# A change to a kernel

A Trainium2 kernel in raw Bass for eight cores. Each change is traced through the code before it is run; then its result is given, and at the end why.

## The inputs

From the reference program:

~~~python
kernel_name = 'mk_prb_d1_jaxref_2048_3d7a72'
def setup_inputs(seed: int = 0):
    np.random.seed(seed)
    _w = jnp.asarray
    def _L0_attn_setup():
        import jax, jax.numpy as jnp
        import numpy as np
        EMBED_DIM = 2048
        NUM_HEADS = 16
        HEAD_DIM = EMBED_DIM // NUM_HEADS
        SCALE = HEAD_DIM ** (-0.5)
        NEG = -9000000000000000.0
        def _act_quant(x):
            s = 127.0 / jnp.clip(jnp.max(jnp.abs(x), axis=-1, keepdims=True), 1e-05)
            return jnp.clip(jnp.round(x * s), -128.0, 127.0) / s
        def _weight_quant(w):
            s = 1.0 / jnp.clip(jnp.mean(jnp.abs(w)), 1e-05)
            return jnp.clip(jnp.round(w * s), -1.0, 1.0) / s
        def _bitlinear(x, w):
            xq = x + jax.lax.stop_gradient(_act_quant(x) - x)
            wq = w + jax.lax.stop_gradient(_weight_quant(w) - w)
            return jnp.einsum('bnc,oc->bno', xq, wq)
        key = jax.random.key(seed)
        k1, k2, k3 = jax.random.split(key, 3)
        x = jax.random.normal(k1, (2, 2048, EMBED_DIM), dtype=jnp.float32)
        w_qkv = jax.random.normal(k2, (3 * EMBED_DIM, EMBED_DIM), dtype=jnp.float32) * EMBED_DIM ** (-0.5)
        w_proj = jax.random.normal(k3, (EMBED_DIM, EMBED_DIM), dtype=jnp.float32) * EMBED_DIM ** (-0.5)
        return {'x': x, 'w_qkv': w_qkv, 'w_proj': w_proj}
    _L0_attn_in = _L0_attn_setup()
    def _L0_ffn_setup():
        import jax, jax.numpy as jnp
        import numpy as np
        EPS_LN = 1e-05
        EPS_ACT = 1e-05
        EPS_W = 1e-08
        def _layer_norm(x):
            mu = jnp.mean(x, axis=-1, keepdims=True)
            xc = x - mu
            var = jnp.mean(xc * xc, axis=-1, keepdims=True)
            return xc * jax.lax.rsqrt(var + EPS_LN)
        def _activation_quant(x):
            scale = 127.0 / jnp.clip(jnp.max(jnp.abs(x), axis=-1, keepdims=True), EPS_ACT)
            return jnp.clip(jnp.round(x * scale), -128, 127) / scale
        def _weight_quant(w):
            scale = jnp.clip(jnp.mean(jnp.abs(w)), EPS_W)
            return jnp.clip(jnp.round(w / scale), -1, 1) * scale
        def _bitlinear(x, w, b):
            xn = _layer_norm(x)
            xq = _activation_quant(xn)
            wq = _weight_quant(w)
            return jnp.einsum('bsd,fd->bsf', xq, wq) + b
        key = jax.random.key(seed)
        k1, k2, k3, k4, k5 = jax.random.split(key, 5)
        d_model, d_ff = (2048, 8192)
        B, S = (4, 2048)
        x = jax.random.normal(k1, (B, S, d_model), dtype=jnp.float32)
        lim1 = 1.0 / np.sqrt(d_model)
        lim2 = 1.0 / np.sqrt(d_ff)
        w1 = jax.random.uniform(k2, (d_ff, d_model), jnp.float32, -lim1, lim1)
        b1 = jax.random.uniform(k3, (d_ff,), jnp.float32, -lim1, lim1)
        w2 = jax.random.uniform(k4, (d_model, d_ff), jnp.float32, -lim2, lim2)
        b2 = jax.random.uniform(k5, (d_model,), jnp.float32, -lim2, lim2)
        return {'x': x, 'w1': w1, 'b1': b1, 'w2': w2, 'b2': b2}
    _L0_ffn_in = _L0_ffn_setup()
    _d = {
        "L0_attn_x": _L0_attn_in["x"],
        "L0_attn_w_qkv": _L0_attn_in["w_qkv"],
        "L0_attn_w_proj": _L0_attn_in["w_proj"],
        "L0_ffn_w1": _L0_ffn_in["w1"],
        "L0_ffn_b1": _L0_ffn_in["b1"],
        "L0_ffn_w2": _L0_ffn_in["w2"],
        "L0_ffn_b2": _L0_ffn_in["b2"],
    }
    _x0 = _d["L0_attn_x"]
    _d["L0_attn_x"] = jax.random.normal(jax.random.fold_in(jax.random.key(seed), 1), (4, 2048, 2048), dtype=_x0.dtype)
    del _x0
    return _d
~~~

## The kernel

This version passes the check below. Parts that the changes do not touch are left out, as marked.

~~~python
import contextlib
import numpy as np
import ml_dtypes
import concourse.bass as bass
import concourse.mybir as mybir
from concourse.bass_utils import run_bass_kernel_spmd
F32 = mybir.dt.float32
BF16 = mybir.dt.bfloat16
I32 = mybir.dt.int32
AF = mybir.ActivationFunctionType
ALU = mybir.AluOpType
AX = mybir.AxisListType.X
P = 128
C = 2048
F = 8192
# ... lines 16 to 18 left out
CC = C // P
FC = F // P
NT = NOWN // P
NP = 8
NG = 8
# ... lines 24 to 31 left out
NSLOT = NG * 16
NA = 48
N1 = 64
NPJ = 16
N2 = 64
LASTUNIT = (3, 5, 9, 11, 19, 19)
class Sig:
    def __init__(self, nc, name, before, book):
        self.sem = nc.alloc_semaphore(name)
        self.n = 0
        self.before = before.get(name, {}) if before else None
        self.named = book.setdefault(name, {})
    def up(self, key=None, by=1):
        self.n += by
        if key is not None:
            self.named[key] = self.n
        return by
    def at(self, key):
        return 1 if self.before is None else self.before[key]
class Ring:
# ... lines 52 to 54 left out
    def sem(self, k):
        return self.sems[k % self.n]
    def full(self, k):
        return 16 * (k // self.n + 1)
def nblk(i):
    return 2 * i + 2
def slot_of(sg):
    g, s = divmod(sg, 16)
    return g, s // 8, ORDER[s % 8]
def fillers(s):
    return range(20 * s // 16, 20 * (s + 1) // 16)
def chunks(u):
    return range(32 * (u - 4) // 28, 32 * (u - 3) // 28) if u >= 4 else range(0)
# ... lines 68 to 73 stand in the diff
    x_all = nc.dram_tensor("x_all", [TALL, C], F32, kind="ExternalInput")
    wa = nc.dram_tensor("wa", [NA, P, 2048], F32, kind="ExternalInput")
    wp = nc.dram_tensor("wp", [NPJ, P, 2048], F32, kind="ExternalInput")
    w1 = nc.dram_tensor("w1", [N1, P, 2048], F32, kind="ExternalInput")
    w2 = nc.dram_tensor("w2", [N2, P, 2048], F32, kind="ExternalInput")
    b1 = nc.dram_tensor("b1", [P, F], F32, kind="ExternalInput")
    b2 = nc.dram_tensor("b2", [P, C], F32, kind="ExternalInput")
# ... lines 81 to 83 left out
    out = nc.dram_tensor("out", [NOWN, C], F32, kind="ExternalOutput")
    xf_d = nc.dram_tensor("xf_d", [NT, P, C], BF16, kind="Internal")
    o_d = nc.dram_tensor("o_d", [NOWN, C], BF16, kind="Internal")
    h_d = nc.dram_tensor("h_d", [NOWN, F], BF16, kind="Internal")
# ... lines 88 to 100 left out
    ones = const("ones", P, F32, 4)
# ... lines 102 to 115 left out
    wsc = const("wsc", 24, F32, 4)
    qs = const("qs", 8, F32, 4)
    dqv = const("dqv", 16, F32, 4)
    dq1 = const("dq1", 8, F32, 4)
    dqp = const("dqp", 8, F32, 4)
# ... lines 121 to 126 left out
    hsum = const("hsum", 128, F32, 4)
    hsq = const("hsq", 128, F32, 4)
# ... lines 129 to 131 left out
    def at(name, cols, dt, kb):
        return nc.alloc_sbuf_tensor_at(name, [P, cols], dt, offset=MAP + int(kb * KB))
    xqT = at("xqT", CC * TALL, BF16, 0)
# ... lines 135 to 146 left out
    xs = [at(f"xs{i}", C, F32, xkb[i]) for i in range(8)]
    xqb = [at(f"xqb{i}", C, BF16, 104 + 4 * i) for i in range(2)]
    yf = at("yf", C, F32, 112)
# ... lines 150 to 162 stand in the diff
    ar = [at(f"ar{i}", 512, F32, 176 + 2 * i) for i in range(4)]
    qb = [at(f"qb{i}", 2048, BF16, 184 + 4 * i) for i in range(2)]
# ... lines 165 to 174 stand in the diff
        xT = [st.enter_context(nc.psum_tensor(f"xT{i}", [P, 1024], BF16)) for i in range(6)]
    with contextlib.ExitStack() as st:
        st.enter_context(nc.psum_tensor("xT_again", [P, 3072], F32))
        bcp = st.enter_context(nc.psum_tensor("bcp", [P, 512], F32))
        scp = st.enter_context(nc.psum_tensor("scp", [P, 512], F32))
    with contextlib.ExitStack() as st:
# ... lines 181 to 183 left out
        ac = [st.enter_context(nc.psum_tensor(f"ac{i}", [P, 512], F32)) for i in range(2)]
    with contextlib.ExitStack() as st:
        bk = [st.enter_context(nc.psum_tensor(f"bk{i}", [P, 512], F32)) for i in range(8)]
    with contextlib.ExitStack() as st:
        st.enter_context(nc.psum_tensor("bk_again", [P, 2048], F32))
# ... lines 189 to 195 left out
    ld_xf = ring("ld_xf", 8)
    st_o = ring("st_o", 2)
    ld_b1 = ring("ld_b1", 2)
    ld_b2 = ring("ld_b2", 2)
    ld_o = ring("ld_o", 2)
    st_h = ring("st_h", 4)
# ... lines 202 to 209 left out
    v_small = sig("v_small")
# ... lines 211 to 213 left out
    v_tern = sig("v_tern")
# ... lines 215 to 217 left out
    v_z = sig("v_z")
    v_run = sig("v_run")
    v_qp = sig("v_qp")
    v_hq = sig("v_hq")
    v_acc = sig("v_acc")
    v_out = sig("v_out")
    a_sum = sig("a_sum")
# ... lines 225 to 227 left out
    a_o = sig("a_o")
    a_h = sig("a_h")
    a_sq = sig("a_sq")
# ... lines 231 to 237 left out
    p_sc = sig("p_sc")
    p_u = sig("p_u")
# ... lines 240 to 242 left out
    p_f = sig("p_f")
# ... lines 244 to 257 left out
    def piece_dst(n, lo, hi):
        if n < NA:
            return wq[n % 6][:, lo:hi]
        if n < NA + N1 + NPJ:
            f, k = divmod(n - NA, 4)
            return wr[f % 2][:, k * 2048 + lo:k * 2048 + hi]
        return w2q[(n - NA - N1 - NPJ) % 4][:, lo:hi]
    with nc.Block() as block:
        @block.sync
        def _(s):
# ... lines 268 to 270 left out
            for n in range(NA):
                if n == 0:
                    s.wait_ge(ld_x.sem(3), ld_x.full(3))
                if n >= 5:
                    s.wait_ge(a_sum.sem, a_sum.at(n - 5))
                dst = (ws + ss)[n % 5]
                s.dma_start(out=dst[:, :], in_=wa[n, :, :]).then_inc(ld_sum.sem(n), 16)
            def load_piece(n):
                if n < 3:
                    s.wait_ge(a_sum.sem, a_sum.at(45 + n))
                else:
                    s.wait_ge(v_tern.sem, v_tern.at((n - 3, 1)))
# ... lines 283 to 295 stand in the diff
            for b in range(2 * NT):
                s.wait_ge(st_hq.sem(b), st_hq.full(b))
                s.dma_start(out=hqT[2 + b // NT][b % NT][:, :], in_=hq_d[b, :, :]).then_inc(ld_hq.sem(b), 16)
                if b % 4 == 3:
                    load_piece(NA + 84 + b // 4)
            for n in range(NA + 88, NA + N1 + NPJ + N2):
                load_piece(n)
        @block.gpsimd
        def _(g):
# ... lines 305 to 317 left out
            def store_o(gr):
                g.wait_ge(a_o.sem, a_o.at(16 * gr + 15))
                g.dma_start(out=bass.AP(o_d, gr * 256, [[C, P], [P * C, NT], [1, 256]]),
                            in_=os_[gr % 2][:, :]).then_inc(st_o.sem(gr), 16)
            for n in range(N1 + NPJ + N2):
                if n < 2:
                    g.wait_ge(a_sum.sem, a_sum.at(43 + n))
# ... lines 325 to 333 stand in the diff
                g.dma_start(out=b1s[f % 2][:, :], in_=b1[:, f * 512:(f + 1) * 512]).then_inc(ld_b1.sem(f), 16)
# ... lines 335 to 348 stand in the diff
                g.wait_ge(a_h.sem, a_h.at(u))
                g.dma_start(out=h_d[t * P:(t + 1) * P, f * 512:(f + 1) * 512],
                            in_=hr[u % 4][:, :]).then_inc(st_h.sem(u), 16)
            g.wait_ge(a_sq.sem, a_sq.at(127))
# ... lines 353 to 355 left out
            def store_acc(u):
                g.wait_ge(v_acc.sem, v_acc.at(u))
                g.dma_start(out=acc_d[u, :, :], in_=ar[u % 4][:, :]).then_inc(st_acc.sem(u), 16)
# ... lines 359 to 366 left out
            def load_xr(k):
                o, t = divmod(k, NT)
# ... lines 369 to 376 left out
            def load_acc(k):
                if k >= 8:
                    g.wait_ge(st_out.sem(k - 8), st_out.full(k - 8))
                g.dma_start(out=ao[k % 8][:, :], in_=acc_d[k, :, :]).then_inc(ld_acc.sem(k), 16)
            def add_x(k):
                o = k // NT
                g.wait_ge(ld_xr.sem(k), ld_xr.full(k))
                g.wait_ge(ld_b2.sem(o), ld_b2.full(o))
                g.tensor_tensor(xr[k % 4][:, :], xr[k % 4][:, :], b2s[o % 2][:, :],
                                ALU.add).then_inc(g_xs.sem, g_xs.up(k))
                g.wait_ge(ld_acc.sem(k), ld_acc.full(k))
# ... lines 388 to 390 left out
            g.wait_ge(p_f.sem, p_f.at((19, 7)))
            for k in range(28, 32):
                g.wait_ge(st_acc.sem(k), st_acc.full(k))
            for b in range(14, 16):
                g.wait_ge(st_hq.sem(b), st_hq.full(b))
# ... lines 396 to 419 left out
            for t in range(NT):
                g.wait_ge(st_out.sem(24 + t), st_out.full(24 + t))
        @block.vector
        def _(v):
            def tern_half(n, h):
                lo, hi = h * 1024, (h + 1) * 1024
                if n < NA:
                    col = 0
                    if h == 0 and n >= 6:
                        v.wait_ge(p_u.sem, p_u.at((n // 6 - 1, LASTUNIT[n % 6])))
# ... lines 430 to 436 stand in the diff
                else:
                    col = 3
                    m = n - NA - N1 - NPJ
                    if h == 0 and m < 4:
                        v.wait_ge(p_f.sem, p_f.at((18, 7)))
                    elif h == 0 and m % 16 == 3:
                        v.wait_ge(p_f2.sem, p_f2.at(m // 16 * NT - 1))
                    elif h == 0:
                        v.wait_ge(p_w2.sem, p_w2.at(m - 4))
                if h == 0:
                    v.wait_ge(ld_w.sem(n), ld_w.full(n))
                near = wi[n % 3][:, lo:hi]
                v.tensor_scalar(near, ws[n % 3][:, lo:hi], wsc[:, 4 + col:5 + col], 1.0, ALU.mult,
                                ALU.min).then_inc(v_tern.sem, v_tern.up())
                v.wait_ge(v_tern.sem, v_tern.n)
                v.tensor_scalar(piece_dst(n, lo, hi), near, -1.0, None,
                                ALU.max).then_inc(v_tern.sem, v_tern.up((n, h)))
            def wscale_sum(col, lo, hi):
                v.wait_ge(a_sum.sem, a_sum.at(hi - 1))
                v.reduce_sum(wsc[:, 12 + col:13 + col], cs[:, lo:hi],
                             axis=AX).then_inc(v_small.sem, v_small.up(("wsum", col)))
            def wscale_fin(col, src, count, eps):
                v.wait_ge(p_sc.sem, p_sc.at(col))
                v.tensor_scalar(wsc[:, col:col + 1], src, 1.0 / count, eps, ALU.mult,
                                ALU.max).then_inc(v_small.sem, v_small.up())
                v.wait_ge(v_small.sem, v_small.n)
                v.reciprocal(wsc[:, 4 + col:5 + col], wsc[:, col:col + 1]).then_inc(
                    v_small.sem, v_small.up(("wsc", col)))
                v.wait_ge(v_small.sem, v_small.n)
            v.memset(kc[:, 0:1], MAGIC).then_inc(v_small.sem, v_small.up())
            v.memset(kc[:, 1:2], LNEPS).then_inc(v_small.sem, v_small.up("kc"))
            v.memset(ones[:, :], 1.0).then_inc(v_small.sem, v_small.up("ones"))
            def x_stats(p):
                for j in range(2):
                    t = 2 * p + j
                    v.wait_ge(ld_x.sem(t), ld_x.full(t))
# ... lines 473 to 568 left out
            v.tensor_tensor(wsc[:, 16:17], wsc[:, 0:1], wsc[:, 0:1], ALU.mult).then_inc(v_small.sem, v_small.up())
            v.wait_ge(v_small.sem, v_small.n)
            v.tensor_scalar(qs[:, 0:8], amq[:, 0:24:3], wsc[:, 16:17], SCALE, ALU.mult,
                            ALU.mult).then_inc(v_small.sem, v_small.up())
            v.tensor_scalar(dqv[:, 0:16:2], amq[:, 0:24:3], wsc[:, 0:1], None,
                            ALU.mult).then_inc(v_small.sem, v_small.up())
            v.tensor_scalar(dqv[:, 1:16:2], amq[:, 1:24:3], wsc[:, 0:1], None,
                            ALU.mult).then_inc(v_small.sem, v_small.up("dqv"))
            def k_evac(gr, j):
                hd, ch = (0, j) if j < 4 else (1, j - 6)
                v.wait_ge(p_u.sem, p_u.at((gr, j)))
                v.tensor_tensor(kT[2 * (gr % 2) + hd][:, ch * 512:(ch + 1) * 512], ac[(20 * gr + j) % 2][:, :],
                                bck[:, ch * 512:(ch + 1) * 512], ALU.mult).then_inc(v_k.sem, v_k.up((gr, j)))
            v.wait_ge(v_bck.sem, v_bck.n)
            v.wait_ge(v_small.sem, v_small.n)
            for n, evacs in ((0, ()), (1, (0, 1)), (2, (2, 3)), (3, (6, 7)), (4, (8, 9)), (5, ()), (6, ()),
                             (7, ()), (8, ()), (9, ())):
                tern_half(n, 0)
                tern_half(n, 1)
                for j in evacs:
                    k_evac(0, j)
            def pT_copy(sg, b):
                gr, hd, i = slot_of(sg)
                nb_ = min(8, nblk(i) - 8 * b) * P
                v.wait_ge(p_t.sem, p_t.at((sg, b)))
                if b == 0 and sg >= 2:
# ... lines 595 to 600 stand in the diff
                    pT_copy(sg - 2, 1)
                if sg < NSLOT:
                    gr, hd, i = slot_of(sg)
                    if sg == 80:
                        wscale_sum(1, NA, NA + N1)
# ... lines 606 to 611 stand in the diff
                    v.tensor_reduce(mx[:, sg % 2:sg % 2 + 1], sp_[:, 0:nblk(i) * P], op=ALU.max, axis=AX,
                                    negate=True).then_inc(v_nb.sem, v_nb.up())
                    v.wait_ge(v_nb.sem, v_nb.n)
                    v.tensor_tensor(nb[:, sg % 2:sg % 2 + 1], mx[:, sg % 2:sg % 2 + 1], qs[:, i:i + 1],
                                    ALU.mult).then_inc(v_nb.sem, v_nb.up(sg))
                if 1 <= sg <= NSLOT:
                    pT_copy(sg - 1, 0)
                    v.wait_ge(a_exp.sem, a_exp.at(sg - 1))
                    if sg >= 5:
                        v.wait_ge(a_o.sem, a_o.at(sg - 5))
                    v.reciprocal(rinv[:, (sg - 1) % 4:(sg - 1) % 4 + 1],
                                 rsum[:, (sg - 1) % 4:(sg - 1) % 4 + 1]).then_inc(v_nb.sem, v_nb.up(("ri", sg - 1)))
                if g < 7:
# ... lines 625 to 661 stand in the diff
                                apply_absolute_value=True).then_inc(v_small.sem, v_small.up())
                v.wait_ge(v_small.sem, v_small.n)
                v.tensor_scalar(qst[:, 8 + q:9 + q], qst[:, q:q + 1], ACTEPS, 1.0 / 127.0, ALU.max,
                                ALU.mult).then_inc(v_small.sem, v_small.up())
                v.wait_ge(v_small.sem, v_small.n)
                v.reciprocal(qst[:, 16 + q:17 + q], qst[:, 8 + q:9 + q]).then_inc(
                    v_small.sem, v_small.up(("qp", q)))
            def qp_quant(q):
                v.wait_ge(a_qy.sem, a_qy.at(q))
                if q >= 2:
# ... lines 672 to 688 stand in the diff
            v.tensor_reduce(hst[:, 0:8], bass.AP(rmx, 0, [[NT * 512, P], [512, NT], [1, 512]]), op=ALU.max,
                            axis=AX).then_inc(v_small.sem, v_small.up())
            v.tensor_reduce(hst[:, 8:16], bass.AP(rmn, 0, [[NT * 512, P], [512, NT], [1, 512]]), op=ALU.min,
                            axis=AX).then_inc(v_small.sem, v_small.up())
            v.wait_ge(a_sq.sem, a_sq.at(127))
            v.tensor_reduce(hst[:, 16:24], bass.AP(hsum, 0, [[128, P], [16, NT], [1, 16]]), op=ALU.add,
                            axis=AX).then_inc(v_small.sem, v_small.up())
            v.tensor_reduce(hst[:, 24:32], bass.AP(hsq, 0, [[128, P], [16, NT], [1, 16]]), op=ALU.add,
                            axis=AX).then_inc(v_small.sem, v_small.up())
            v.wait_ge(v_small.sem, v_small.n)
            v.tensor_scalar(hst[:, 16:24], hst[:, 16:24], 1.0 / F, None, ALU.mult).then_inc(
                v_small.sem, v_small.up())
            v.wait_ge(v_small.sem, v_small.n)
            v.tensor_tensor(hst[:, 32:40], hst[:, 16:24], hst[:, 16:24], ALU.mult).then_inc(
                v_small.sem, v_small.up())
            v.wait_ge(v_small.sem, v_small.n)
            v.scalar_tensor_tensor(hst[:, 40:48], hst[:, 24:32], 1.0 / F, hst[:, 32:40], ALU.mult,
# ... lines 706 to 719 left out
            v.tensor_tensor(hst[:, 96:104], hst[:, 80:88], hst[:, 88:96], ALU.mult).then_inc(
                v_small.sem, v_small.up())
            v.wait_ge(v_small.sem, v_small.n)
            v.tensor_scalar(hst[:, 104:112], hst[:, 96:104], ACTEPS, 1.0 / 127.0, ALU.max, ALU.mult).then_inc(
# ... lines 724 to 727 left out
            v.tensor_tensor(hst[:, 112:120], hst[:, 0:8], hst[:, 88:96], ALU.mult).then_inc(
                v_small.sem, v_small.up())
            v.wait_ge(v_small.sem, v_small.n)
            v.scalar_tensor_tensor(hst[:, 120:128], hst[:, 16:24], -1.0, hst[:, 112:120], ALU.mult,
                                   ALU.mult).then_inc(v_small.sem, v_small.up("hab"))
            v.tensor_scalar(dq2[:, 0:8], hst[:, 104:112], wsc[:, 3:4], None, ALU.mult).then_inc(
                v_small.sem, v_small.up("dq2"))
            v.tensor_scalar(dqp[:, 0:8], qst[:, 8:16], wsc[:, 2:3], None, ALU.mult).then_inc(
                v_small.sem, v_small.up("dqp"))
            v.wait_ge(v_small.sem, v_small.n)
            def hq_quant(c):
# ... lines 739 to 741 left out
                v.tensor_scalar(qq[c % 2][:, :], qy[c % 2][:, :], MAGIC, MAGIC, ALU.add,
                                ALU.subtract).then_inc(v_hq.sem, v_hq.up(c))
            def acc_evac(u):
                o, t = divmod(u, NT)
# ... lines 746 to 752 stand in the diff
                for c in chunks(u):
                    hq_quant(c)
                tern_half(NA + 4 * (17 + o) + t // 2, t % 2)
# ... lines 756 to 758 left out
            def out_evac(o):
                for t in range(NT):
# ... lines 761 to 763 left out
                    v.scalar_tensor_tensor(ao[t][:, :], bk[t][:, :], dq2[:, t:t + 1], ao[t][:, :],
                                           ALU.mult, ALU.add).then_inc(v_out.sem, v_out.up(k))
            for m in range(4, N2):
                if m >= 16 and m % 16 == 3:
                    out_evac(m // 16 - 1)
                tern_half(NA + N1 + NPJ + m, 0)
                tern_half(NA + N1 + NPJ + m, 1)
            out_evac(3)
        @block.scalar
        def _(a):
            def piece_sum(n, buf, sem, full):
                a.wait_ge(sem, full)
                a.activation(buf[:, :], buf[:, :], AF.Abs,
                             accum_out=cs[:, n:n + 1]).then_inc(a_sum.sem, a_sum.up(n))
            def sum_a(n):
                piece_sum(n, (ws + ss)[n % 5], ld_sum.sem(n), ld_sum.full(n))
            def sum_b(n):
                piece_sum(NA + n, ss[n % 2], ld_sum2.sem(n), ld_sum2.full(n))
            def x_center(p):
                a.wait_ge(v_small.sem, v_small.at(("xst", p)))
                a.activation(sds[:, 3 * p:3 * p + 2], mv[:, 4 * p + 1:4 * p + 4:2], AF.Sqrt, bias=kc[:, 1:2],
                             scale=1.0).then_inc(a_x.sem, a_x.up())
                a.activation(sds[:, 3 * p + 2:3 * p + 3], ve[:, 3 * p + 2:3 * p + 3], AF.Sqrt, bias=kc[:, 1:2],
                             scale=1.0).then_inc(a_x.sem, a_x.up())
                for j in range(2):
                    t = 2 * p + j
                    a.activation(xs[t % 8][:, :], xs[t % 8][:, :], AF.Identity, bias=nm[:, t:t + 1],
                                 scale=1.0).then_inc(a_x.sem, a_x.up(("xc", t)))
            def x_scaled(p):
# ... lines 793 to 795 left out
                a.activation(yf[:, :], xs[2 * p % 8][:, :], AF.Identity, bias=kc[:, 0:1],
                             scale=ya[:, 3 * p + 2:3 * p + 3]).then_inc(a_x.sem, a_x.up(("yf", p)))
                a.wait_ge(a_x.sem, a_x.n)
                for j in range(2):
                    t = 2 * p + j
                    a.activation(xs[t % 8][:, :], xs[t % 8][:, :], AF.Identity, bias=kc[:, 0:1],
                                 scale=ya[:, 3 * p + j:3 * p + j + 1]).then_inc(a_x.sem, a_x.up(("y", t)))
# ... lines 803 to 813 left out
            for n in range(4 * NP, NA):
                sum_a(n)
            def qv_evac(gr, j):
                u = 20 * gr + j
                a.wait_ge(p_u.sem, p_u.at((gr, j)))
                if j < 12:
                    hd, ch = (0, j - 4) if j < 6 else (1, j - 10)
                    a.activation(qT[2 * (gr % 2) + hd][:, ch * 512:(ch + 1) * 512], ac[u % 2][:, :], AF.Copy,
                                 scale=1.0).then_inc(a_qv.sem, a_qv.up((gr, j)))
                else:
                    for e in range(2):
                        t = 2 * (j - 12) + e
                        a.activation(vv[gr % 2][:, t * 256:(t + 1) * 256], ac[u % 2][:, e * 256:(e + 1) * 256],
                                     AF.Copy, scale=dqv[:, t:t + 1]).then_inc(a_qv.sem, a_qv.up((gr, j)))
            a.wait_ge(v_small.sem, v_small.at("dqv"))
            for n, j in enumerate((4, 5, 10, 11, 12, 13, 14, 15, 16, 17, 18, 19)):
# ... lines 830 to 835 stand in the diff
                    gr, hd, i = slot_of(sg)
                    a.wait_ge(v_nb.sem, v_nb.at(sg))
# ... lines 838 to 841 left out
                    a.activation(pr[sg % 2][:, 0:nblk(i) * P], sp_[:, 0:nblk(i) * P], AF.Exp,
                                 bias=nb[:, sg % 2:sg % 2 + 1], scale=qs[:, i:i + 1],
                                 accum_out=rsum[:, sg % 4:sg % 4 + 1]).then_inc(a_exp.sem, a_exp.up(sg))
                if sg >= 2:
# ... lines 846 to 848 left out
                    a.wait_ge(v_nb.sem, v_nb.at(("ri", so)))
                    if so % 16 == 0 and gr >= 2:
# ... lines 851 to 892 stand in the diff
            def load_h(c):
                q, t = part_of(c)
# ... lines 895 to 900 left out
            def h_scaled(c):
# ... lines 902 to 907 left out
                else:
                    a.wait_ge(ld_h.sem(c // 2), ld_h.full(c // 2))
                    src = ql[c // 2 % 2]
                a.activation(qy[c % 2][:, :], src[:, :], AF.Identity, bias=hst[:, 120 + t:121 + t],
                             scale=hst[:, 112 + t:113 + t]).then_inc(a_hy.sem, a_hy.up(c))
            for q in range(4):
                a.wait_ge(st_h.sem(124 + q), st_h.full(124 + q))
# ... lines 915 to 918 left out
            a.activation(hst[:, 56:64], hst[:, 48:56], AF.Sqrt, bias=kc[:, 1:2], scale=1.0).then_inc(
# ... lines 920 to 923 left out
            for c in range(32):
# ... lines 925 to 932 left out
                for hh in range(2):
                    a.wait_ge(p_hT.sem, p_hT.at((c, hh)))
                    dst = hqT[q][t] if q < 2 else qb[c // 2 % 2]
                    a.activation(dst[:, hh * 1024:(hh + 1) * 1024], bt[2 * (c % 2) + hh][:, :], AF.Copy,
                                 scale=1.0).then_inc(a_hT.sem, a_hT.up((c, hh)))
# ... lines 938 to 940 left out
        def _(te):
            te.wait_ge(ld_const.sem, ld_const.at("all"))
            te.wait_ge(v_small.sem, v_small.at("ones"))
# ... lines 944 to 966 left out
            te.wait_ge(v_small.sem, v_small.at(("wsum", 0)))
# ... lines 968 to 971 left out
            def acc_free(u):
                gr, j = divmod(u, 20)
                if j < 4 or 6 <= j < 10:
                    te.wait_ge(v_k.sem, v_k.at((gr, j)))
                else:
                    te.wait_ge(a_qv.sem, a_qv.at((gr, j)))
            def unit(gr, j):
                u = 20 * gr + j
                acc = ac[u % 2]
# ... lines 981 to 1037 left out
            def attn_v(sg):
# ... lines 1039 to 1043 left out
                if sg >= 1:
                    te.wait_ge(a_o.sem, a_o.at(sg - 1))
                for q in range(n):
                    m = te.matmul(op[:, 0:P], pT[sg % 2][:, q * P:(q + 1) * P],
# ... lines 1048 to 1053 stand in the diff
                    acc_free(118)
                    te.wait_ge(v_small.sem, v_small.at(("wsum", 1)))
# ... lines 1056 to 1061 stand in the diff
                    probs_t(sg - 1, 0)
                if sg >= 2:
                    attn_v(sg - 2)
# ... lines 1065 to 1081 stand in the diff
                    te.wait_ge(a_xp.sem, a_xp.at((q - 1, 1)))
                for hh in range(2):
                    for e in range(8):
                        m = te.transpose(bt[2 + hh][:, e * P:(e + 1) * P],
                                         qq[q % 2][:, (8 * hh + e) * P:(8 * hh + e + 1) * P], idb[:, :])
                    m.then_inc(p_xp.sem, p_xp.up((q, hh)))
            def hq_t(c):
                te.wait_ge(v_hq.sem, v_hq.at(c))
# ... lines 1090 to 1096 stand in the diff
                    for e in range(8):
# ... lines 1098 to 1123 stand in the diff
                    te.wait_ge(a_xp.sem, a_xp.at((t, 1)))
# ... lines 1125 to 1131 stand in the diff
                for c in chunks(u):
                    hq_t(c)
            for o in range(4):
                for k in range(16):
                    n = 16 * o + k
                    te.wait_ge(v_tern.sem, v_tern.at((NA + N1 + NPJ + n, 1)))
                    for e in range(4):
                        fc = 4 * k + e
                        q = fc // 16
# ... lines 1141 to 1147 stand in the diff
                                te.wait_ge(v_out.sem, v_out.at((o - 1) * NT + t))
                            if o == 0 and q >= 2 and fc % 16 == 0:
                                te.wait_ge(ld_hq.sem((q - 2) * NT + t), 16)
                            m = te.matmul(bk[t][:, :], hqT[q][t][:, (fc % 16) * P:(fc % 16 + 1) * P],
                                          w2q[n % 4][:, e * 512:(e + 1) * 512],
# ... lines 1153 to 1155 left out
                            elif e == 3 and t == NT - 1:
# ... lines 1157 to 1165 left out
def stage_inputs(x, wqkv, wproj, w1v, b1v, w2v, b2v):
    idb = np.eye(P).astype(ml_dtypes.bfloat16)
    idf = np.eye(P).astype(np.float32)
    kp = pieces_of(wqkv[C:2 * C], P, C)
    qp = pieces_of(wqkv[0:C], P, C)
# ... lines 1171 to 1212 left out
~~~

## The check

Each version is built for the chip and then run in the instruction-level simulator with its race detector on. The run must end, and the outputs must be finite and agree with the reference within bounds. A version can fail by a data race, a semaphore race, a deadlock, NaN or inf, wrong values, a read of memory that it has not written, or a refusal by the build. The simulator fills memory that was never written with NaN and refuses most reads of bytes that still belong to an earlier tile. The race detector takes semaphore waits and drains, with what follows from them, as order. Queue order serves between TensorE's matmuls and transposes, except in the row-tile case below; on another engine it does not order a compute instruction's write after an earlier compute instruction's read, whatever the distance. It also counts as data races, when nothing orders them, two engines on one PSUM bank and 32-partition quadrant, reads included; two matmuls from different row tiles of one tiling mode into one bank and quadrant; and two Pool instructions in which different Q7 cores both read or both write the same 16 partitions, the cores being counted from each operand's start partition. A wait on an engine's compute instruction covers its earlier compute instructions. Most reads of SBUF or PSUM bytes last written under another tensor's name are refused, padding included.

## Change 1, to the kernel above

~~~diff
--- before.py
+++ after.py
@@ -68,6 +68,11 @@
 def part_of(c):
     b, even = c // 2, c % 2 == 0
     return (b // NT if even else 2 + b // NT), b % NT
+def early(s):
+    return range(16 * (s - 2) // 14, 16 * (s - 1) // 14) if s >= 2 else range(0)
+def early_gelu(s):
+    return range(early(s).start // 2 * 2 - 2, early(s).start // 2 * 2) if (
+        s >= 3 and early(s).start // 2 > early(s - 1).start // 2) else range(0)
 def build_once(before):
     book = {}
     nc = bass.Bass("TRN2", target_bir_lowering=False)
@@ -150,13 +155,13 @@
     xq1 = at("xq1", C, BF16, 144)
     xq1T = at("xq1T", C, BF16, 148)
     xf = [at(f"xf{t}", C, BF16, 4 * t) for t in range(NT)]
-    wr = [at(f"wr{i}", CC * 512, BF16, 32 + 16 * i) for i in range(2)]
+    wr = [at(f"wr{i}", CC * 512, BF16, (128, 48)[i]) for i in range(2)]
     ql = [at(f"ql{i}", C, BF16, 64 + 4 * i) for i in range(2)]
     qy = [at(f"qy{i}", C, F32, 72 + 8 * i) for i in range(2)]
     qq = [at(f"qq{i}", C, BF16, 88 + 4 * i) for i in range(2)]
     xp = [at(f"xp{t}", C, BF16, 96 + 4 * t) for t in range(NT)]
-    rmx = at("rmx", NT * 512, BF16, 128)
-    rmn = at("rmn", NT * 512, BF16, 136)
+    rmx = at("rmx", NT * 512, BF16, 32)
+    rmn = at("rmn", NT * 512, BF16, 40)
     hr = [at(f"hr{i}", 512, BF16, 144 + i) for i in range(4)]
     b1s = [at(f"b1s{i}", 512, F32, 148 + 2 * i) for i in range(2)]
     zz = [at(f"zz{i}", 512, F32, 176 + 2 * i) for i in range(8)]
@@ -165,10 +170,10 @@
     xr = [at(f"xr{i}", 512, F32, 48 + 2 * i) for i in range(4)]
     b2s = [at(f"b2s{i}", 512, F32, 56 + 2 * i) for i in range(2)]
     ao = [at(f"ao{i}", 512, F32, 176 + 2 * i) for i in range(8)]
-    w2q = [at(f"w2q{i}", 2048, BF16, 32 + 4 * i) for i in range(4)]
+    w2q = [at(f"w2q{i}", 2048, BF16, 128 + 4 * i) for i in range(4)]
     def hq_at(q, t):
         if q == 1:
-            return 128 + 4 * t if t < 6 else 192 + 4 * (t - 6)
+            return (32, 36, 40, 44, 144, 148, 192, 196)[t]
         return (0, 0, 64, 96)[q] + 4 * t
     hqT = [[at(f"hqT{q}_{t}", 2048, BF16, hq_at(q, t)) for t in range(NT)] for q in range(4)]
     with contextlib.ExitStack() as st:
@@ -283,13 +288,13 @@
                 s.dma_start(out=ws[n % 3][:, :], in_=piece_src(n)).then_inc(ld_w.sem(n), 16)
             for n in range(NA):
                 load_piece(n)
-            for n in range(NA, NA + 3):
+            for n in range(NA, NA + 7):
                 load_piece(n)
             s.wait_ge(p_u.sem, p_u.at((7, 19)))
             s.wait_ge(st_xf.sem(7), st_xf.full(7))
             for t in range(NT):
                 s.dma_start(out=xf[t][:, :], in_=xf_d[t, :, :]).then_inc(ld_xf.sem(t), 16)
-            for n in range(NA + 3, NA + 84):
+            for n in range(NA + 7, NA + 84):
                 load_piece(n)
             s.wait_ge(p_f.sem, p_f.at((19, 7)))
             s.wait_ge(a_hT.sem, a_hT.at((31, 1)))
@@ -325,9 +330,8 @@
                 else:
                     g.wait_ge(a_sum.sem, a_sum.at(NA + n - 2))
                 g.dma_start(out=ss[n % 2][:, :], in_=piece_src(NA + n)).then_inc(ld_sum2.sem(n), 16)
-                if n >= 34 and (n - 34) % 16 == 0:
-                    store_o((n - 34) // 16)
-            store_o(7)
+                if n in (32, 52, 71, 90, 109, 128):
+                    store_o((n - 32) // 19)
             def load_b1(f):
                 if f >= 2:
                     g.wait_ge(v_z.sem, v_z.at((f - 2, 7)))
@@ -335,14 +339,17 @@
             g.wait_ge(p_u.sem, p_u.at((7, 19)))
             load_b1(0)
             load_b1(1)
-            for q in range(2):
-                g.wait_ge(st_o.sem(6 + q), st_o.full(6 + q))
+            store_o(6)
             for u in range(16 * NT):
                 f, t = divmod(u, NT)
                 if t == 1 and 1 <= f < 15:
                     load_b1(f + 1)
-                if t == 0 and 1 <= f <= 8:
-                    q = f - 1
+                if u == early_gelu(15).stop:
+                    store_o(7)
+                    for q in range(2):
+                        g.wait_ge(st_o.sem(6 + q), st_o.full(6 + q))
+                if t == 0 and 3 <= f <= 10:
+                    q = f - 3
                     if q >= 2:
                         g.wait_ge(a_qy.sem, a_qy.at(q - 2))
                     g.dma_start(out=ql[q % 2][:, :], in_=o_d[q * P:(q + 1) * P, :]).then_inc(ld_o.sem(q), 16)
@@ -430,7 +437,9 @@
                 elif n < NA + N1 + NPJ:
                     col = 1 if n < NA + N1 else 2
                     f = (n - NA) // 4
-                    if h == 0 and f < 2:
+                    if f == 0 and h == 0:
+                        v.wait_ge(p_u.sem, p_u.at((7, LASTUNIT[n - NA])))
+                    elif h == 0 and f < 2:
                         v.wait_ge(p_u.sem, p_u.at((7, 19)))
                     elif h == 0:
                         v.wait_ge(p_f.sem, p_f.at((f - 2, 7)))
@@ -595,6 +604,28 @@
                     v.wait_ge(p_o.sem, p_o.at(sg - 2))
                 v.tensor_copy(pT[sg % 2][:, b * 1024:b * 1024 + nb_], tp[:, 0:nb_]).then_inc(
                     v_pT.sem, v_pT.up((sg, b)))
+            def z_evac(u):
+                f, t = divmod(u, NT)
+                v.wait_ge(p_f.sem, p_f.at((f, t)))
+                v.wait_ge(ld_b1.sem(f), ld_b1.full(f))
+                if u >= 8:
+                    v.wait_ge(a_sq.sem, a_sq.at(u - 8))
+                else:
+                    v.wait_ge(a_sum.sem, a_sum.at(191))
+                v.scalar_tensor_tensor(zz[u % 8][:, :], (ac[u % 2] if u < 16 else bk[(u - 16) % 6])[:, :], dq1[:, t:t + 1], b1s[f % 2][:, :],
+                                       ALU.mult, ALU.add).then_inc(v_z.sem, v_z.up((f, t)))
+            def run_ext(u):
+                f, t = divmod(u, NT)
+                v.wait_ge(a_h.sem, a_h.at(u))
+                tm = rmx[:, t * 512:(t + 1) * 512]
+                tn = rmn[:, t * 512:(t + 1) * 512]
+                if f == 0:
+                    v.tensor_copy(tm, hr[u % 4][:, :]).then_inc(v_run.sem, v_run.up())
+                    v.tensor_copy(tn, hr[u % 4][:, :]).then_inc(v_run.sem, v_run.up(u))
+                else:
+                    v.wait_ge(v_run.sem, v_run.at(u - 8))
+                    v.tensor_tensor(tm, tm, hr[u % 4][:, :], ALU.max).then_inc(v_run.sem, v_run.up())
+                    v.tensor_tensor(tn, tn, hr[u % 4][:, :], ALU.min).then_inc(v_run.sem, v_run.up(u))
             for sg in range(NSLOT + 2):
                 g, s = divmod(sg, 16)
                 if sg >= 2 and nblk(slot_of(sg - 2)[2]) > 8:
@@ -606,6 +637,11 @@
                         wscale_fin(1, ac[0][:, 0:1], float(C * F), 1.0e-8)
                         v.tensor_scalar(dq1[:, 0:8], amq[:, 2:24:3], wsc[:, 1:2], None,
                                         ALU.mult).then_inc(v_small.sem, v_small.up("dq1"))
+                    if sg == 112:
+                        wscale_sum(2, NA + N1, NA + N1 + NPJ)
+                        wscale_sum(3, NA + N1 + NPJ, 192)
+                        wscale_fin(2, ac[0][:, 0:1], float(C * C), 1.0e-5)
+                        wscale_fin(3, ac[1][:, 0:1], float(C * F), 1.0e-8)
                     v.wait_ge(p_s.sem, p_s.at(sg))
                     if sg >= 2:
                         v.wait_ge(a_exp.sem, a_exp.at(sg - 2))
@@ -625,37 +661,21 @@
                     if s % 4 != 3:
                         k = s - s // 4
                         n = 10 + 6 * g + k // 2
-                        if n < NA:
+                        if n < NA + 4:
                             tern_half(n, k % 2)
                     for j in fillers(s):
                         if j < 4 or 6 <= j < 10:
                             k_evac(g + 1, j)
                 elif sg < NSLOT:
-                    tern_half(NA + s // 2, s % 2)
-            wscale_sum(2, NA + N1, NA + N1 + NPJ)
-            wscale_sum(3, NA + N1 + NPJ, 192)
-            wscale_fin(2, ac[0][:, 0:1], float(C * C), 1.0e-5)
-            wscale_fin(3, ac[1][:, 0:1], float(C * F), 1.0e-8)
-            def z_evac(u):
-                f, t = divmod(u, NT)
-                v.wait_ge(p_f.sem, p_f.at((f, t)))
-                v.wait_ge(ld_b1.sem(f), ld_b1.full(f))
-                if u >= 8:
-                    v.wait_ge(a_sq.sem, a_sq.at(u - 8))
-                v.scalar_tensor_tensor(zz[u % 8][:, :], bk[u % 6][:, :], dq1[:, t:t + 1], b1s[f % 2][:, :],
-                                       ALU.mult, ALU.add).then_inc(v_z.sem, v_z.up((f, t)))
-            def run_ext(u):
-                f, t = divmod(u, NT)
-                v.wait_ge(a_h.sem, a_h.at(u))
-                tm = rmx[:, t * 512:(t + 1) * 512]
-                tn = rmn[:, t * 512:(t + 1) * 512]
-                if f == 0:
-                    v.tensor_copy(tm, hr[u % 4][:, :]).then_inc(v_run.sem, v_run.up())
-                    v.tensor_copy(tn, hr[u % 4][:, :]).then_inc(v_run.sem, v_run.up(u))
-                else:
-                    v.wait_ge(v_run.sem, v_run.at(u - 8))
-                    v.tensor_tensor(tm, tm, hr[u % 4][:, :], ALU.max).then_inc(v_run.sem, v_run.up())
-                    v.tensor_tensor(tn, tn, hr[u % 4][:, :], ALU.min).then_inc(v_run.sem, v_run.up(u))
+                    if s < 4:
+                        tern_half(NA + 4 + s, 0)
+                        tern_half(NA + 4 + s, 1)
+                    for u in early(s):
+                        z_evac(u)
+                    if s >= 8:
+                        tern_half(NA + 8 + (s - 8) // 2, s % 2)
+                    for u in early_gelu(s - 1):
+                        run_ext(u)
             def qp_scale(q):
                 v.wait_ge(ld_o.sem(q), ld_o.full(q))
                 v.tensor_reduce(qst[:, q:q + 1], ql[q % 2][:, :], op=ALU.max, axis=AX,
@@ -672,17 +692,17 @@
                     v.wait_ge(p_xp.sem, p_xp.at((q - 2, 1)))
                 v.tensor_scalar(qq[q % 2][:, :], qy[q % 2][:, :], MAGIC, None,
                                 ALU.subtract).then_inc(v_qp.sem, v_qp.up(q))
-            for u in range(16 * NT):
+            for u in range(early_gelu(14).stop, 14):
+                run_ext(u)
+            for u in range(16, 16 * NT):
                 f, t = divmod(u, NT)
-                if 1 <= f:
-                    tern_half(NA + 4 * (f + 1) + t // 2, t % 2)
-                if 1 <= f <= 8 and t == 1:
-                    qp_scale(f - 1)
-                if 1 <= f <= 8 and t == 5:
-                    qp_quant(f - 1)
+                tern_half(NA + 4 * (f + 1) + t // 2, t % 2)
+                if 3 <= f <= 10 and t == 1:
+                    qp_scale(f - 3)
+                if 3 <= f <= 10 and t == 5:
+                    qp_quant(f - 3)
                 z_evac(u)
-                if u >= 2:
-                    run_ext(u - 2)
+                run_ext(u - 2)
             run_ext(126)
             run_ext(127)
             v.wait_ge(v_run.sem, v_run.n)
@@ -746,7 +766,7 @@
                 v.wait_ge(p_f.sem, p_f.at((16 + o, t)))
                 if u >= 4:
                     v.wait_ge(st_acc.sem(u - 4), st_acc.full(u - 4))
-                v.tensor_scalar(ar[u % 4][:, :], bk[(u + 2) % 4][:, :], dqp[:, t:t + 1], None,
+                v.tensor_scalar(ar[u % 4][:, :], bk[u % 4][:, :], dqp[:, t:t + 1], None,
                                 ALU.mult).then_inc(v_acc.sem, v_acc.up(u))
             for u in range(32):
                 o, t = divmod(u, NT)
@@ -830,6 +850,20 @@
                 qv_evac(0, j)
                 if n < 10:
                     sum_b(n)
+            def gelu(u):
+                f, t = divmod(u, NT)
+                a.wait_ge(v_z.sem, v_z.at((f, t)))
+                if u >= 4:
+                    a.wait_ge(st_h.sem(u - 4), st_h.full(u - 4))
+                    a.wait_ge(v_run.sem, v_run.at(u - 4))
+                    a.wait_ge(a_sq.sem, a_sq.at(u - 4))
+                a.activation(hr[u % 4][:, :], zz[u % 8][:, :], AF.Gelu, bias=0.0, scale=1.0,
+                             accum_out=hsum[:, t * 16 + f:t * 16 + f + 1]).then_inc(a_h.sem, a_h.up(u))
+            def square(u):
+                f, t = divmod(u, NT)
+                a.wait_ge(a_h.sem, a_h.at(u))
+                a.activation(zz[u % 8][:, :], hr[u % 4][:, :], AF.Square, bias=0.0, scale=1.0,
+                             accum_out=hsq[:, t * 16 + f:t * 16 + f + 1]).then_inc(a_sq.sem, a_sq.up(u))
             for sg in range(NSLOT + 2):
                 g, s = divmod(sg, 16)
                 if sg < NSLOT:
@@ -851,42 +885,32 @@
                         a.wait_ge(st_o.sem(gr - 2), st_o.full(gr - 2))
                     a.activation(os_[gr % 2][:, i * 256 + hd * P:i * 256 + hd * P + P], op[:, 0:P], AF.Copy,
                                  scale=rinv[:, so % 4:so % 4 + 1]).then_inc(a_o.sem, a_o.up(so))
-                if sg < NSLOT:
-                    for n in range(10 + 134 * sg // 128, 10 + 134 * (sg + 1) // 128):
+                if sg < 112:
+                    for n in range(10 + 134 * sg // 112, 10 + 134 * (sg + 1) // 112):
                         sum_b(n)
                 if g < 7:
                     for j in fillers(s):
                         if 4 <= j < 6 or j >= 10:
                             qv_evac(g + 1, j)
-            def gelu(u):
-                f, t = divmod(u, NT)
-                a.wait_ge(v_z.sem, v_z.at((f, t)))
-                if u >= 4:
-                    a.wait_ge(st_h.sem(u - 4), st_h.full(u - 4))
-                    a.wait_ge(v_run.sem, v_run.at(u - 4))
-                    a.wait_ge(a_sq.sem, a_sq.at(u - 4))
-                a.activation(hr[u % 4][:, :], zz[u % 8][:, :], AF.Gelu, bias=0.0, scale=1.0,
-                             accum_out=hsum[:, t * 16 + f:t * 16 + f + 1]).then_inc(a_h.sem, a_h.up(u))
-            def square(u):
-                f, t = divmod(u, NT)
-                a.wait_ge(a_h.sem, a_h.at(u))
-                a.activation(zz[u % 8][:, :], hr[u % 4][:, :], AF.Square, bias=0.0, scale=1.0,
-                             accum_out=hsq[:, t * 16 + f:t * 16 + f + 1]).then_inc(a_sq.sem, a_sq.up(u))
+                elif sg < NSLOT:
+                    for u in early_gelu(s):
+                        gelu(u)
+                        square(u)
             def qp_scaled(q):
                 a.wait_ge(v_small.sem, v_small.at(("qp", q)))
                 if q >= 2:
                     a.wait_ge(v_qp.sem, v_qp.at(q - 2))
                 a.activation(qy[q % 2][:, :], ql[q % 2][:, :], AF.Identity, bias=kc[:, 0:1],
                              scale=qst[:, 16 + q:17 + q]).then_inc(a_qy.sem, a_qy.up(q))
-            for u in range(16 * NT):
+            for u in range(early_gelu(15).stop, 16 * NT):
                 f, t = divmod(u, NT)
                 gelu(u)
                 square(u)
-                if 1 <= f <= 8 and t == 2:
-                    qp_scaled(f - 1)
-                if 2 <= f <= 9 and t == 0:
+                if 3 <= f <= 10 and t == 2:
+                    qp_scaled(f - 3)
+                if 4 <= f <= 11 and t == 0:
                     for hh in range(2):
-                        q = f - 2
+                        q = f - 4
                         a.wait_ge(p_xp.sem, p_xp.at((q, hh)))
                         a.activation(xp[q][:, hh * 1024:(hh + 1) * 1024], bt[2 + hh][:, :], AF.Copy,
                                      scale=1.0).then_inc(a_xp.sem, a_xp.up((q, hh)))
@@ -1048,6 +1072,27 @@
                                   vv[gr % 2][:, q * 256 + hd * P:q * 256 + hd * P + P],
                                   start=(q == 0), stop=(q == n - 1))
                 m.then_inc(p_o.sem, p_o.up(sg))
+            def ffn_unit(u):
+                f, t = divmod(u, NT)
+                if u < 2:
+                    te.wait_ge(v_small.sem, v_small.at(("wsc", 3)))
+                elif u < 16:
+                    te.wait_ge(v_z.sem, v_z.at(divmod(u - 2, NT)))
+                elif u < 22:
+                    if u == 21:
+                        te.wait_ge(a_o.sem, a_o.at(NSLOT - 1))
+                else:
+                    te.wait_ge(v_z.sem, v_z.at(divmod(u - 6, NT)))
+                if f == 0:
+                    te.wait_ge(ld_xf.sem(t), ld_xf.full(t))
+                acc = ac[u % 2] if u < 16 else bk[(u - 16) % 6]
+                for cc in range(CC):
+                    if t == 0 and cc % 4 == 0:
+                        te.wait_ge(v_tern.sem, v_tern.at((NA + 4 * f + cc // 4, 1)))
+                    m = te.matmul(acc[:, :], xf[t][:, cc * P:(cc + 1) * P],
+                                  wr[f % 2][:, cc * 512:(cc + 1) * 512],
+                                  start=(cc == 0), stop=(cc == CC - 1))
+                m.then_inc(p_f.sem, p_f.up((f, t)))
             for sg in range(NSLOT + 2):
                 g, s = divmod(sg, 16)
                 if sg == 80:
@@ -1056,6 +1101,14 @@
                     te.matmul(ac[0][:, 0:1], ones[:, :], wsc[:, 13:14], start=True, stop=True).then_inc(
                         p_sc.sem, p_sc.up(1))
                     te.wait_ge(v_small.sem, v_small.at(("wsc", 1)))
+                if sg == 112:
+                    acc_free(158)
+                    acc_free(159)
+                    te.wait_ge(v_small.sem, v_small.at(("wsum", 3)))
+                    te.matmul(ac[0][:, 0:1], ones[:, :], wsc[:, 14:15], start=True, stop=True).then_inc(
+                        p_sc.sem, p_sc.up(2))
+                    te.matmul(ac[1][:, 0:1], ones[:, :], wsc[:, 15:16], start=True, stop=True).then_inc(
+                        p_sc.sem, p_sc.up(3))
                 if sg < NSLOT:
                     scores(sg)
                 if 1 <= sg <= NSLOT:
@@ -1065,17 +1118,11 @@
                 if g < 7:
                     for j in fillers(s):
                         unit(g + 1, j)
+                elif sg < NSLOT:
+                    for u in early(s):
+                        ffn_unit(u)
                 if 1 <= sg <= NSLOT and nblk(slot_of(sg - 1)[2]) > 8:
                     probs_t(sg - 1, 1)
-            acc_free(158)
-            acc_free(159)
-            te.wait_ge(v_small.sem, v_small.at(("wsum", 3)))
-            te.matmul(ac[0][:, 0:1], ones[:, :], wsc[:, 14:15], start=True, stop=True).then_inc(
-                p_sc.sem, p_sc.up(2))
-            te.matmul(ac[1][:, 0:1], ones[:, :], wsc[:, 15:16], start=True, stop=True).then_inc(
-                p_sc.sem, p_sc.up(3))
-            te.wait_ge(a_o.sem, a_o.at(NSLOT - 1))
-            te.wait_ge(v_small.sem, v_small.at(("wsc", 3)))
             def xp_t(q):
                 te.wait_ge(v_qp.sem, v_qp.at(q))
                 if q >= 1:
@@ -1090,7 +1137,7 @@
                 if c >= 2:
                     te.wait_ge(a_hT.sem, a_hT.at((c - 2, 1)))
                 elif c == 0:
-                    te.wait_ge(v_z.sem, v_z.at((15, 5)))
+                    te.wait_ge(v_z.sem, v_z.at((15, 3)))
                 else:
                     te.wait_ge(a_xp.sem, a_xp.at((7, 1)))
                 for hh in range(2):
@@ -1098,26 +1145,15 @@
                         m = te.transpose(bt[2 * (c % 2) + hh][:, e * P:(e + 1) * P],
                                          qq[c % 2][:, (8 * hh + e) * P:(8 * hh + e + 1) * P], idb[:, :])
                     m.then_inc(p_hT.sem, p_hT.up((c, hh)))
-            for f in range(16):
-                for t in range(NT):
-                    u = f * NT + t
-                    if u >= 6:
-                        te.wait_ge(v_z.sem, v_z.at(divmod(u - 6, NT)))
-                    if f == 0:
-                        te.wait_ge(ld_xf.sem(t), ld_xf.full(t))
-                    for cc in range(CC):
-                        if t == 0 and cc % 4 == 0:
-                            te.wait_ge(v_tern.sem, v_tern.at((NA + 4 * f + cc // 4, 1)))
-                        m = te.matmul(bk[u % 6][:, :], xf[t][:, cc * P:(cc + 1) * P],
-                                      wr[f % 2][:, cc * 512:(cc + 1) * 512],
-                                      start=(cc == 0), stop=(cc == CC - 1))
-                    m.then_inc(p_f.sem, p_f.up((f, t)))
-                    if 1 <= f <= 8 and t == 7:
-                        xp_t(f - 1)
+            for u in range(16, 16 * NT):
+                f, t = divmod(u, NT)
+                ffn_unit(u)
+                if 3 <= f <= 10 and t == 7:
+                    xp_t(f - 3)
             for u in range(4 * NT):
                 o, t = divmod(u, NT)
                 if u < 4:
-                    te.wait_ge(v_z.sem, v_z.at((15, (2, 3, 6, 7)[u])))
+                    te.wait_ge(v_z.sem, v_z.at((15, 4 + u)))
                 else:
                     te.wait_ge(v_acc.sem, v_acc.at(u - 4))
                 if o == 0:
@@ -1125,7 +1161,7 @@
                 for cc in range(CC):
                     if t == 0 and cc % 4 == 0:
                         te.wait_ge(v_tern.sem, v_tern.at((NA + 4 * (16 + o) + cc // 4, 1)))
-                    m = te.matmul(bk[(u + 2) % 4][:, :], xp[t][:, cc * P:(cc + 1) * P],
+                    m = te.matmul(bk[u % 4][:, :], xp[t][:, cc * P:(cc + 1) * P],
                                   wr[o % 2][:, cc * 512:(cc + 1) * 512],
                                   start=(cc == 0), stop=(cc == CC - 1))
                 m.then_inc(p_f.sem, p_f.up((16 + o, t)))
@@ -1141,7 +1177,7 @@
                         for t in range(NT):
                             if fc == 0 and o == 0:
                                 if t < 4:
-                                    te.wait_ge(v_acc.sem, v_acc.at((30, 31, 28, 29)[t]))
+                                    te.wait_ge(v_acc.sem, v_acc.at(28 + t))
                                 else:
                                     te.wait_ge(a_hT.sem, a_hT.at((30 + (t - 4) // 2, t % 2)))
                             elif fc == 0:
~~~

### Trace

1. Diff hunks in order.
 - `early`, `early_gelu`: new index ranges for group 7.
 - SBUF: `wr[0]` to 128 (`wr[1]` stays at 48), `rmx`/`rmn` to 32/40, `w2q` to 128, and `hqT` q=1 offsets.
 - sync: pieces up to NA+6 are loaded before the `xf` reload.
 - gpsimd: `store_o` schedule, with 6 and 7 late; `ql` loads at f 3..10.
 - vector: `tern_half` gate for f=0; `z_evac` and `run_ext` move up; scale columns 2 and 3 at sg 112; early trips in group 7; tail loops.
 - vector `acc_evac`: bank `u % 4`.
 - scalar: `gelu`/`square` move up, `sum_b` is packed into 112 slots, the main loop starts at `early_gelu(15).stop`.
 - TensorE: `ffn_unit` on `ac` for u<16 and on `bk[(u-16)%6]` after; scale matmuls at sg 112; gates of `hq_t`, the projection and the last stage.

2. `early(s)` by hand, starts 16(s-2)//14: s=2:0, 3:1, 4:2, 5:3, 6:4, 7:5, 8:6, 9:8, 10:9, 11:10, 12:11, 13:12, 14:13, 15:14, with stop 16 at s=15. Units 0..15 are each covered once, and the tail starts at 16 on both TensorE and VectorE. No gap here.

3. `early_gelu(s)` needs `early(s).start // 2 > early(s - 1).start // 2`, otherwise it gives `range(0)`. Halved starts: s=3:0, 4:1, 5:1, 6:2, 7:2, 8:3, 9:4, 10:4, 11:5, 12:5, 13:6, 14:6, 15:7. Non-empty results are s=4 (0,1), 6 (2,3), 8 (4,5), 9 (6,7), 11 (8,9), 13 (10,11), 15 (12,13). At s=14 the test is 6 > 6, false, so `early_gelu(14)` is `range(0)`.

4. Scalar side: units 0..13 in the loop, then `range(early_gelu(15).stop, 16 * NT)` = 14..127. `early_gelu(15).stop` is 14, so every unit is done once. gpsimd's `store_o(7)` at u=14 comes before its wait on `a_h.at(14)`, and `a_o` of slot 127 comes before `gelu(14)` on ScalarE. That part is consistent.

5. Vector side: the loop runs `for u in early_gelu(s - 1): run_ext(u)` for s up to 15, hence `early_gelu` up to 14, giving units 0..11. The remainder is `for u in range(early_gelu(14).stop, 14): run_ext(u)`. Does it start at 12? `range(0).stop` is 0. So it emits `run_ext` for 0..13, and units 0..11 are emitted a second time.

6. What does the repeat do to the counters? `Sig.up` does `self.n += by` and `self.named[key] = self.n`. `run_ext(u)` ends with `v_run.up(u)`, so the second emission overwrites `named[u]`. The second build reads these values through `at`, which returns `self.before[key]`. First emissions: units 0..7 (f=0) add 2 each, as do 8..11 (f=1), so `v_run` is 24 after the loop. In the repeat, unit 0 ends at 26, unit 1 at 28, unit 4 at 34. So `v_run.at(0)` is 26, while its first emission reached only 2.

7. Who waits on these early? `gelu(u)` for u>=4 has `a.wait_ge(v_run.sem, v_run.at(u - 4))`. The first is `gelu(4)`, at s=8, sg=120: it waits for 26. VectorE can supply 26 only after leaving its slot loop, because the loop gives at most 24.

8. Can VectorE leave the loop without ScalarE passing `gelu(4)`? At sg=122 it runs `pT_copy(121, 0)`, then `v.wait_ge(a_exp.sem, a_exp.at(sg - 1))` with sg-1 = 121. The exp of slot 121 is issued by ScalarE at sg=121, behind `gelu(4)` in the same stream. The Trainium skill's PSUM page says the ScalarE queue is strict FIFO, and the sequencer does not go past a blocked wait in its program. So the exp of 121 never runs, VectorE stays in the loop, and `v_run` never reaches 26.

9. Is there a second closure independent of this? `run_ext(8)`, at s=12, has `v.wait_ge(v_run.sem, v_run.at(u - 8))`, which is again 26, on VectorE itself. Its own increment lies later in its own stream, so it would stop there too. The cycle holds on every schedule.

10. PSUM moves, briefly. Banks of `sp`, `tp` and `op` are in left-out lines, so their exact places are not printed; `ffn_unit(21)` waits `a_o` of 127. For the later stages: (122-16)%6=4, (123-16)%6=5, and 124..127 land in banks 0..3. `hq_t(0)` waits `v_z.at((15, 3))`, which covers u=123 and 122; the projection waits `(15, 4 + u)`, matching its `bk[u % 4]`; the last stage waits `v_acc.at(28 + t)`, and 28+t is in bank t. These agree.

11. `tern_half` in group 6: n = 46 + k//2 reaches 51 at s=13 and 14. It waits `p_u.at((7, LASTUNIT[n - NA]))`; unit 11 is issued at s=9, unit 9 at s=7, unit 5 at s=4 and unit 3 at s=3. No earlier stall there. Where `wq` lies is in left-out lines; the gate per piece fits a piece-by-piece overlap.

12. sync: the load of NA+6 waits tern of NA+3, which is done in group 6, and then `p_u.at((7, 19))` is reachable. Piece NA+7 waits tern of NA+4, issued at s=0 of group 7, after its own load. This part proceeds, so the run does get to sg=120.

13. `rmx`/`rmn` at 32..48 and `wr[1]` at 48..64 lie inside `xqT` (assuming its 64 KiB), whose last reads precede `p_u.at((7, 19))`. The first writes of `rmx` follow `a_h`, `v_z`, `p_f` and the TensorE order behind that unit, and the `wr[1]` writes wait on it directly. Closed.

14. Weighing: the repeated `run_ext` moves the named counts of units 0..11 beyond the slot loop, while ScalarE and VectorE both need them inside it. The stall is certain and sits at sg 120 to 122. The wrong running values the repeat would produce are never reached. No earlier certain fault was found in the printed lines, so the forecast is a deadlock.

Verdict before the run: it deadlocks (chance of passing: 3 in 100).

### Result

The version deadlocked.

~~~text
DeadlockException: Deadlock detected!
simulate(): machine quiescent with 5 timeline(s) still parked — deadlock:
  Core 0: DVE waits for ACT, ACT waits for DVE.
  Core 0: DVE is stuck at I-4531 (EventSemaphore, just before kernel.py:623): a_h (Sem219) is 4 and must be >= 5. ACT I-8676 (Activation, kernel.py:860) would add 1, but comes 2 instructions after I-8674, where ACT is stuck; 123 more instructions would add to it.
  Core 0: ACT is stuck at I-8674 (EventSemaphore, just before kernel.py:860): v_run (Sem209) is 8 and must be >= 26. DVE I-4532 (TensorCopy, kernel.py:623) would add 1, but comes 1 instruction after I-4531, where DVE is stuck; 271 more instructions would add to it.
  Core 0: SP is stuck at I-443 (EventSemaphore, just before kernel.py:288): v_tern (Sem204) is 228 and must be >= 232. DVE I-4556 (TensorScalarPtr, kernel.py:458) would add 1, but comes 25 instructions after I-4531, where DVE is stuck; 539 more instructions would add to it.
  Core 0: PL is stuck at I-1092 (EventSemaphore, just before kernel.py:357): a_h (Sem219) is 4 and must be >= 5. ACT I-8676 (Activation, kernel.py:860) would add 1, but comes 2 instructions after I-8674, where ACT is stuck; 123 more instructions would add to it.
  Core 0: PE is stuck at I-17884 (EventSemaphore, just before kernel.py:1047): a_exp (Sem217) is 121 and must be >= 122. ACT I-8689 (Activation, kernel.py:876) would add 1, but comes 15 instructions after I-8674, where ACT is stuck; 6 more instructions would add to it.
~~~

## Trying a fix

Steps 5 to 7 found it: ACT, stuck before `gelu(4)` with `v_run` at 8, needs the 26 of the repeated `run_ext(0)`; DVE, stuck in `run_ext(4)`, needs that gelu's `a_h` of 5. The remainder must start at 12, which `early_gelu(15).start` supplies.

~~~diff
--- before.py
+++ after.py
@@ -693,5 +693,5 @@
                 v.tensor_scalar(qq[q % 2][:, :], qy[q % 2][:, :], MAGIC, None,
                                 ALU.subtract).then_inc(v_qp.sem, v_qp.up(q))
-            for u in range(early_gelu(14).stop, 14):
+            for u in range(early_gelu(15).start, 14):
                 run_ext(u)
             for u in range(16, 16 * NT):
~~~

Each `run_ext` unit is now emitted once: 0 to 11 in the slots, 12 and 13 after them, 14 onward in the tail. `v_run.at(0)` becomes 2, supplied at s=5 before `gelu(4)` at s=8, and the later pairs follow likewise. The risk is a fault the stall hid: a bank handover at units 16 to 21, or an SBUF overlap in left-out lines. The printed gates agree, so passing is likely. Chance of passing: 85 in 100.

The patched version passed the check.

The run confirms that starting the remainder at 12 removes the stall and that the printed gates hold in the simulator; the patched version was not run on a chip. The patch cures the fault, adds no wait and gives up no early unit. The remainder loop is the one printed place with the slip: the other `.stop` bounds come from `early_gelu(15)`, which is not empty. The new SBUF places and PSUM gates passed together, none tested alone.

## Why change 1 failed

The deciding rule comes from the code: in `Sig.up`, a key used twice keeps the count of its last emission, and `at` hands that count to every wait, early ones included. Before the change one loop with `run_ext(u - 2)`, closed by units 126 and 127, used each key once. A chip would stall as well, since the cycle is in the waits themselves; the Trainium skill's page on debugging hangs lists unsatisfiable semaphore waits as a cause (not run).

The trace in hindsight. The forecast before the first run was right. Steps 5 to 7 decided it, and the message bears out the repeated units and the moved count.

Step 8 is false in where VectorE stops: "At sg=122 it runs `pT_copy(121, 0)`". It stops one slot earlier, at sg=121, s=9, in `run_ext(4)`, on `a_h`. The wait on `a_exp` of 121 that the message shows is TensorE's. The cycle is therefore shorter than traced, but has the same root.

Step 9's second stall was not reached, and the patched version lacks it, since `v_run.at(0)` is 2 there. Steps 10, 11 and 13 rested partly on left-out lines; the patched version's pass answers them for the simulator.

To carry over. When a loop is split into an early part and a tail whose start is a helper range's `.stop`, evaluate the helper at that exact argument, an empty range included. Then recount any semaphore value that is stored by name and overwritten on a second emission.
